# A change to a kernel

A Trainium2 kernel in raw Bass. Each change is traced through the code before it is run; then its result is given, and at the end why.

## The inputs

From the reference program:

~~~python
kernel_name = 'mk_adaln_ffn_d1_seqx_r4_19da4c'
_drawn_inputs = setup_inputs
def setup_inputs(seed: int=0):
    np.random.seed(seed)
    _w = jnp.asarray
    def _rec_inputs():
        import jax
        import jax.numpy as jnp
        _rk = jax.random.key(seed)
        x = -7.109e-05 + 0.9999 * jax.random.normal(jax.random.fold_in(_rk, 1), (32, 64, 512), jnp.float32)
        _lenS = 64 - jax.random.randint(jax.random.fold_in(_rk, 7), (32,), 0, max(1, 64 // 4) + 1, jnp.int32)
        _lenS2 = 64 - jax.random.randint(jax.random.fold_in(_rk, 8), (32,), 0, max(1, 64 // 4) + 1, jnp.int32)
        itok_B_1_198 = jax.random.randint(jax.random.fold_in(_rk, 11), (32,), 1, 199, jnp.int32)
        return (x, itok_B_1_198)
    x, itok_B_1_198 = _rec_inputs()
    def _L0_cond_setup():
        import jax, jax.numpy as jnp
        import numpy as np
        B, C, T = (128, 64, 512)
        S, D = (200, 64)
        key = jax.random.key(seed)
        k1, k2, k3 = jax.random.split(key, 3)
        x = jax.random.normal(k1, (B, C, T), dtype=jnp.float32)
        conditions = jax.random.randint(k2, (B,), 0, S, dtype=jnp.int64)
        weights = jax.random.normal(k3, (S, C, D), dtype=jnp.float32) / jnp.sqrt(jnp.float32(C))
        return {'x': x, 'conditions': conditions, 'weights': weights}
    _L0_cond_all = _L0_cond_setup()
    _L0_cond_in = {k: v for k, v in _L0_cond_all.items() if k in ('weights',)}
    del _L0_cond_all
    def _L0_ffn_setup():
        import jax, jax.numpy as jnp
        import numpy as np
        HID = 512
        N_EXP = 32
        F_EXP = 192
        TOP_K = 6
        F_SH = 384
        B, S = (1, 256)
        key = jax.random.key(seed)
        ks = jax.random.split(key, 8)
        s = 0.02
        return {'hidden_states': jax.random.normal(ks[0], (B, S, HID), dtype=jnp.float32), 'gate_w': jax.random.normal(ks[1], (HID, N_EXP), dtype=jnp.float32) * s, 'wg': jax.random.normal(ks[2], (N_EXP, HID, F_EXP), dtype=jnp.float32) * s, 'wu': jax.random.normal(ks[3], (N_EXP, HID, F_EXP), dtype=jnp.float32) * s, 'wd': jax.random.normal(ks[4], (N_EXP, F_EXP, HID), dtype=jnp.float32) * s, 'sg': jax.random.normal(ks[5], (HID, F_SH), dtype=jnp.float32) * s, 'su': jax.random.normal(ks[6], (HID, F_SH), dtype=jnp.float32) * s, 'sd': jax.random.normal(ks[7], (F_SH, HID), dtype=jnp.float32) * s}
    _L0_ffn_all = _L0_ffn_setup()
    _L0_ffn_in = {k: v for k, v in _L0_ffn_all.items() if k in ('gate_w', 'wg', 'wu', 'wd', 'sg', 'su', 'sd')}
    del _L0_ffn_all
    return {'x': x, 'itok_B_1_198': itok_B_1_198, 'L0_cond_weights': _L0_cond_in['weights'], 'L0_ffn_gate_w': _L0_ffn_in['gate_w'], 'L0_ffn_wg': _L0_ffn_in['wg'], 'L0_ffn_wu': _L0_ffn_in['wu'], 'L0_ffn_wd': _L0_ffn_in['wd'], 'L0_ffn_sg': _L0_ffn_in['sg'], 'L0_ffn_su': _L0_ffn_in['su'], 'L0_ffn_sd': _L0_ffn_in['sd']}
def setup_inputs(seed=0):
    import zlib
    import numpy as np
    out = dict(_drawn_inputs(seed))
    spreads = {}
    factors = {'L0_ffn_gate_w': 5.004, 'L0_ffn_wg': 4.595, 'L0_ffn_wu': 4.495, 'L0_ffn_wd': 4.503}
    for name, (base, spread) in spreads.items():
        noise = np.random.default_rng([zlib.crc32(name.encode()), seed]).standard_normal(out[name].shape)
        drawn = base * np.exp(spread * noise) if base else spread * noise
        out[name] = jnp.asarray(drawn.astype(out[name].dtype))
    for name, factor in factors.items():
        out[name] = (out[name] * factor).astype(out[name].dtype)
    return out
~~~

## The kernel

This version passes the check below. Parts that the changes do not touch are left out, as marked.

~~~python
import concourse.bass as bass
from concourse import mybir
from contextlib import ExitStack
def adaln_moe_kernel(
    nc: bass.Bass,
    x: bass.AP,
    conditions: bass.AP,
    cond_weights: bass.AP,
    gate_w: bass.AP,
    wg: bass.AP,
    wu: bass.AP,
    wd: bass.AP,
# ... lines 13 to 16 left out
):
# ... lines 18 to 25 left out
    ds = bass.ds
    P = 128
    B, C, H = x.shape
    S = cond_weights.shape[0]
    E, _, F = wg.shape
    FS = sg.shape[1]
    T = B * C
    NT = T // P
    HC = H // P
    FC = 2
    FP = F // FC
    SC = FS // P
    TOPK = 6
    TILES = T * TOPK // P + E
    ROW = H + E
    GT = 4
    NG = NT // GT
    STEPS = NG * SC
    RING = 4
    SPLIT_AHEAD = 2
    WGU, WD = HC * 2 * F, FC * H
# ... lines 47 to 53 stand in the diff
    EQUAL_ABOVE = 16.635532
    rows_d = nc.dram_tensor("rows", [T + P, ROW], fp32).ap()
    sums_d = [nc.dram_tensor(f"sum{n}", [T + P, H], fp32).ap() for n in range(2)]
    x_v = x.rearrange("(i b) c t -> (b c) i t", b=2)
    out_v = out.rearrange("(i b) c t -> (b c) i t", b=2)
    sums_v = [s[0:T, :].rearrange("(i p) t -> p i t", p=P) for s in sums_d]
    ctx = ExitStack()
    with ctx:
        def sb(name, shape, dt=fp32):
            return ctx.enter_context(nc.sbuf_tensor(name, shape, dt))
        def sem(name):
            return ctx.enter_context(nc.semaphore(name))
        SGU, SD, HID = HC * 2 * FS, SC * H, SC * GT * P
        arena = sb("arena", [P, 2 * (HC * T + SGU + SD + HID)], fp32r)
        def region(at, n):
            return arena[:, at:at + n]
        at = 0
        yT = [region(at + n * HC * T, HC * T).rearrange("p (c t) -> p c t", c=HC) for n in range(2)]
        at += 2 * HC * T
        sgu_at = at
        sgu = [region(at + n * SGU, SGU).rearrange("p (c f) -> p c f", c=HC) for n in range(2)]
        at += 2 * SGU
        sd_at = at
        sdw = [region(at + n * SD, SD).rearrange("p (c h) -> p c h", c=SC) for n in range(2)]
        at += 2 * SD
        hid = [region(at + n * HID, HID).rearrange("p (c t) -> p c t", c=SC) for n in range(2)]
        ring = region(0, RING * 2 * (WGU + WD)).rearrange("p (r s n) -> p r s n", r=RING, s=2)
        at = RING * 2 * (WGU + WD)
        rowT = [region(at + n * 2 * H, 2 * H).rearrange("p (b c t) -> p b c t", b=2, c=HC) for n in range(2)]
        at += 4 * H
        assert sgu_at < at <= sd_at
        at = sd_at
        actT = [arena[0:FP, at + n * 2 * FC * P:at + (n + 1) * 2 * FC * P]
                .rearrange("p (b c t) -> p b c t", b=2, c=FC) for n in range(2)]
        raw = sb("raw", [P, 2 * (WGU + WD)])
        raw_sgu = raw[:, 0:SGU].rearrange("p (c f) -> p c f", c=HC)
        raw_sd = raw[:, SGU:SGU + SD].rearrange("p (c h) -> p c h", c=SC)
        raw_ring = raw.rearrange("p (r n) -> p r n", r=2)
        x_sb = sb("x_sb", [P, 2, GT, H])
        y_sb = sb("y_sb", [P, 4, H])
        s_sum = y_sb[:, 0:2, :]
        result = [y_sb[:, s, :] for s in range(UNROLL)]
        yT_whole = sb("yT_whole", [P, 2, HC, P])
        mix = sb("mix", [P, NT, P])
        cond_sb = sb("cond_sb", [1, B], i32)
        gate = sb("gate", [P, HC, E])
        hid_f = sb("hid_f", [P, 2, GT * P])
        zeros = sb("zeros", [P, ROW])
        row = sb("row", [P, UNROLL, ROW])
        mix_flat = mix[:, :, :].rearrange("p i d -> p (i d)")
        hots_at = TOPK * NT * E // 2
        chosen = mix_flat[:, 0:hots_at].bitcast(bf16).rearrange("p (k i e) -> p k i e", k=TOPK, i=NT)
# ... lines 106 to 115 left out
        slot_k = sb("slot_k", [P, TOPK, NT])
        slot_i = sb("slot_i", [P, TOPK, NT], i32)
        slot_part_i = sb("slot_part_i", [P, 2, TOPK, NT], i32)
        slot_part = sb("slot_part", [P, 2, TOPK, NT])
        hots = sb("hots", [P, 2, HOTS, 2, P], fp32r)
        before = sb("before", [P, P], bf16)
# ... lines 122 to 130 left out
        iota_j = sb("iota_j", [P, P])
        token_no = sb("token_no", [P, NT])
        reached = sb("reached", [E, P], bf16)
        tile_expert = sb("tile_expert", [P, 1 + TILES])
        tile_expert_i = sb("tile_expert_i", [1, TILES], i32)
        to_split = sb("to_split", [1, 2, TILES])
        to_split_i = sb("to_split_i", [1, TILES], i32)
        found = sb("found", [P, TILES])
        spare = sb("spare", [P, TILES])
        slot_token = sb("slot_token", [P, TILES], i32)
        from_idx = [sb(f"from_idx{s}", [P, 1], i32) for s in range(UNROLL)]
        to_idx = [sb(f"to_idx{s}", [P, 1], i32) for s in range(UNROLL)]
        hot = sb("hot", [P, E])
        weight = sb("weight", [P, 2])
        act_sb = sb("act_sb", [P, 2, F])
        bank = [ctx.enter_context(nc.psum_tensor(f"bank{i}", [P, 512], fp32)) for i in range(8)]
        Y_PS, YT_PS, LOGIT_PS = (bank[0], bank[1]), (bank[2], bank[3]), (bank[4], bank[5])
        RANK_PS, SMALL_PS, EXPERT_PS, SLOT_PS = bank[5], bank[6], bank[6], bank[5]
        SG_PS, SU_PS, SD_PS = (bank[0], bank[1]), (bank[2], bank[3]), (bank[4], bank[7])
# ... lines 150 to 156 stand in the diff
        experts_loaded = sem("experts_loaded")
        mix_zero = sem("mix_zero")
        pool_c = sem("pool_c")
        consts = sem("consts")
        zeros_set = sem("zeros_set")
        y_done = sem("y_done")
        y_copied = sem("y_copied")
        yT_done = sem("yT_done")
        yT_whole_set = sem("yT_whole_set")
        yT_hi_set = sem("yT_hi_set")
        yT_lo_set = sem("yT_lo_set")
        shared_hi_set = sem("shared_hi_set")
        shared_lo_set = sem("shared_lo_set")
        logits_done = sem("logits_done")
        logits_copied = sem("logits_copied")
        y_stored = [sem(f"y_stored{n}") for n in range(4)]
        dve_c = sem("dve_c")
        ranked = sem("ranked")
        scored = sem("scored")
        mask_set = sem("mask_set")
        combine_set = sem("combine_set")
        rank_done = sem("rank_done")
        count_done = sem("count_done")
        tiles_set = sem("tiles_set")
        first_done = sem("first_done")
# ... lines 182 to 188 stand in the diff
        combine_stored = sem("combine_stored")
        sg_done = sem("sg_done")
        su_done = sem("su_done")
        s_silu_set = sem("s_silu_set")
        hid_set = sem("hid_set")
        hid_hi_set = sem("hid_hi_set")
        hid_lo_set = sem("hid_lo_set")
        sd_done = sem("sd_done")
        s_sum_set = sem("s_sum_set")
        s_stored = [sem(f"s_stored{n}") for n in range(2)]
        from_idx_set = sem("from_idx_set")
        to_idx_set = sem("to_idx_set")
# ... lines 201 to 227 left out
        def over_tiles(engine, step):
            for s in range(UNROLL):
                step(0, s)
            with engine.Fori(1, LAST) as q:
                for s in range(UNROLL):
                    step(q, s)
            for s in range(UNROLL):
                step(LAST, s)
        def tile(q, s):
            q, s = q + s // UNROLL, s % UNROLL
            return q * UNROLL + s, q, s
        def first(j, n):
            return isinstance(j, int) and j < n
        def exists(j):
# ... lines 242 to 260 stand in the diff
                split = [region(sgu_at + part * SGU + n, size) for part in range(2)]
            else:
                split = [region(sd_at + part * SD + n - SGU, size) for part in range(2)]
            return raw[:, n:n + size], split[0], split[1]
        def gate_up_parts(e):
            return expert_parts(e, P, 0, WGU)
        def down_parts(e):
            return expert_parts(e, FP, WGU, WD)
        def expert_parts(e, p, n, size):
            return (raw_ring[0:p, ds(e % 2, 1), n:n + size].rearrange("p r n -> p (r n)"),
                    ring[0:p, ds(e % RING, 1), 0, n:n + size].rearrange("p r n -> p (r n)"),
                    ring[0:p, ds(e % RING, 1), 1, n:n + size].rearrange("p r n -> p (r n)"))
        @block.sync
        def _(sp):
            def load_x(g):
                sp.dma_start(x_sb[:, g % 2, :, :], x_v[:, GT * g:GT * g + GT, :]).then_inc(x_in[g % 2], 16)
# ... lines 277 to 282 stand in the diff
            sp.dma_start(raw_sd[:, :, :], sd.rearrange("(c p) h -> p c h", p=P)).then_inc(shared_in, 16)
            for i in range(NT):
                sp.wait_ge(y_copied, i + 1)
                sp.dma_start(rows_d[i * P:(i + 1) * P, 0:H], y_sb[:, i % 4, :]).then_inc(y_stored[i % 4], 16)
                if i % GT == GT - 1:
                    sp.wait_ge(y_done, i + 1)
                    load_x((i // GT + 2) % NG)
            sp.wait_ge(zeros_set, 1)
            sp.dma_start(rows_d[T:T + P, :], zeros[:, :]).then_inc(inits_stored, 16)
            sp.dma_start(sums_d[0][T:T + P, :], zeros[:, 0:H]).then_inc(inits_stored, 16)
            sp.dma_start(sums_d[1][T:T + P, :], zeros[:, 0:H]).then_inc(inits_stored, 16)
            sp.dma_start(sums_v[1], zeros[:, 0:H].rearrange("p (o h) -> p o h", o=1).to_broadcast([P, NT, H]))\
                .then_inc(inits_stored, 16)
            def load_expert(e, s):
                gu = raw_ring[:, s, 0:WGU].rearrange("p (c f) -> p c f", c=HC)
                down = raw_ring[0:FP, s, WGU:WGU + WD].rearrange("p (c h) -> p c h", c=FC)
                sp.dma_start(gu[:, :, 0:F], wg[ds(e, 1)].rearrange("e (c p) f -> p (e c) f", p=P))\
                    .then_inc(expert_in[s], 16)
                sp.dma_start(gu[:, :, F:2 * F], wu[ds(e, 1)].rearrange("e (c p) f -> p (e c) f", p=P))\
                    .then_inc(expert_in[s], 16)
                sp.dma_start(down, wd[ds(e, 1)].rearrange("e (c p) h -> p (e c) h", p=FP))\
                    .then_inc(expert_in[s], 16)
            sp.wait_ge(shared_lo_set, len(SHARED_PIECES))
            for e in range(2):
                load_expert(e, e)
            for e in range(2):
                sp.wait_ge(expert_in[e], 3 * 16)
                sp.sem_inc(experts_loaded, 1)
            for g in range(NG):
                for i in range(GT * g, GT * g + GT):
                    sp.wait_ge(s_sum_set, i + 1)
                    sp.dma_start(sums_d[0][i * P:(i + 1) * P, :], s_sum[:, i % 2, :]).then_inc(s_stored[i % 2], 16)
                if g < NG - 2:
                    load_x(g + 2)
                if g == 1:
                    sp.wait_ge(combine_set, 1)
                    sp.dma_start(rows_d[0:T, H:ROW].rearrange("(i p) e -> p i e", p=P), combine)\
                        .then_inc(combine_stored, 16)
            with sp.Fori(1, E // 2) as q:
                for s in range(2):
                    sp.wait_ge(gu_lo_set, q * 2 + s - 1)
                    sp.wait_ge(d_lo_set, q * 2 + s - 1)
                    load_expert(q * 2 + s, s)
                    sp.wait_ge(expert_in[s], (q + 1) * (3 * 16))
                    sp.sem_inc(experts_loaded, 1)
            for n in range(2):
                sp.wait_ge(added[n], 16 * (TILES // 2))
            sp.wait_ge(d_lo_set, E)
            def load_sums(g):
                if g >= 2:
                    sp.wait_ge(out_stored[g % 2], 16 * (g // 2))
                second = raw_ring[:, g % 2, 0:GT * H].rearrange("p (i h) -> p i h", h=H)
                sp.dma_start(x_sb[:, g % 2, :, :], sums_v[0][:, GT * g:GT * g + GT, :]).then_inc(sums_in[g % 2], 16)
                sp.dma_start(second, sums_v[1][:, GT * g:GT * g + GT, :]).then_inc(sums_in[g % 2], 16)
            load_sums(0)
            load_sums(1)
            for g in range(NG):
                sp.wait_ge(total_set, g + 1)
                sp.dma_start(out_v[:, GT * g:GT * g + GT, :], x_sb[:, g % 2, :, :]).then_inc(out_stored[g % 2], 16)
                if g + 2 < NG:
                    load_sums(g + 2)
            for n in range(2):
                sp.wait_ge(out_stored[n], 16 * NG // 2)
        @block.gpsimd
        def _(pool):
            nc.gpsimd.memset(mix[:, :, :], 0.0).then_inc(mix_zero, 1)
            nc.gpsimd.memset(ident[:, :], 0.0).then_inc(pool_c, 1)
            nc.gpsimd.memset(ones[:, :], 1.0).then_inc(pool_c, 1)
# ... lines 351 to 357 stand in the diff
            for to, pattern, base, down in (
                    (iota_e, [[1, E]], 0, 0), (iota_j, [[1, P]], 0, 0),
                    (token_no, [[P, NT]], 1, 1), (steps, [[P, T // P - 1]], P, 0),
# ... lines 361 to 366 stand in the diff
            pool.wait_ge(combine_stored, 16)
            pool.wait_ge(inits_stored, 16 * 4)
            def gather(q, s):
                j, q, s = tile(q, s)
                if not first(j, UNROLL):
                    pool.wait_ge(rowT_done, j - UNROLL + 1)
                    pool.wait_ge(weight_set, j - UNROLL + 1)
                    pool.sem_inc(slots_freed, 1)
                nc.gpsimd.tensor_copy(from_idx[s][:, :], slot_token[:, ds(j, 1)]).then_inc(from_idx_set, 1)
                pool.wait_ge(from_idx_set, j + 1)
                pool.sem_inc(gathers_begun, 1)
# ... lines 378 to 380 left out
            def scatter(q, s):
# ... lines 382 to 385 left out
                nc.gpsimd.tensor_copy(to_idx[s][:, :], slot_token[:, ds(j, 1)]).then_inc(to_idx_set, 1)
# ... lines 387 to 389 left out
                pool.indirect_dma_start(
                    out=sums_d[s % 2], out_offset=bass.IndirectOffsetOnAxis(ap=to_idx[s][:, 0:1], axis=0),
                    in_=result[s], in_offset=None, compute_op=ALU.add).then_inc(added[s % 2], 16)
            def step(q, s):
                j = q * UNROLL + s
                if exists(j + UNROLL):
                    gather(q, s + UNROLL)
                if not first(j, LAG):
                    scatter(q, s - LAG)
            for j in range(UNROLL):
                gather(0, j)
            for s in range(2):
                pool.wait_ge(s_stored[s], 16 * NT // 2)
            over_tiles(pool, step)
            for s in range(UNROLL - LAG, UNROLL):
# ... lines 405 to 411 stand in the diff
                    .then_inc(yT_hi_set, 1)
            for i in range(NT):
                act.wait_ge(y_done, i + 1)
                if i >= 4:
                    act.wait_ge(y_stored[i % 4], 16 * (i // 4))
                    act.wait_ge(yT_done, i - 3)
# ... lines 418 to 424 stand in the diff
            yT_high(NT - 1)
            act.wait_ge(ranked, NT)
            nc.scalar.activation(score, logit, ACT.Sigmoid).then_inc(scored, 1)
            for n in range(STEPS):
                g, f = n // SC, n % SC
                act.wait_ge(sg_done, n + 1)
                if n >= 2:
                    act.wait_ge(hid_lo_set, n - 1)
                nc.scalar.activation(hid_f[:, n % 2, :], SG_PS[n % 2][:, :], ACT.Silu).then_inc(s_silu_set, 1)
                act.wait_ge(hid_set, n + 1)
                if g >= 1:
                    act.wait_ge(sd_done, GT * g)
                nc.scalar.copy(hid[0][:, f, :], hid_f[:, n % 2, :]).then_inc(hid_hi_set, 1)
            def gate_up_high(e):
                whole, hi, _ = gate_up_parts(e)
                nc.scalar.copy(hi, whole).then_inc(gu_hi_set, 1)
            def down_high(e):
                whole, hi, _ = down_parts(e)
                nc.scalar.copy(hi, whole).then_inc(d_hi_set, 1)
            act.wait_ge(su_done, STEPS)
# ... lines 445 to 449 left out
            for s in range(2):
                act.wait_ge(s_stored[s], 16 * NT // 2)
            def rowT_high(q, s):
# ... lines 453 to 456 left out
                nc.scalar.copy(rowT[0][:, s % 2, :, :], XT_PS[s % 2].rearrange("p (c t) -> p c t", c=HC))\
# ... lines 458 to 472 left out
            def step(q, s):
# ... lines 474 to 485 left out
                e = act.value_load(to_split_i[0:1, ds(j, 1)], min_val=0, max_val=E - 1)
# ... lines 487 to 502 left out
        @block.vector
        def _(dve):
            chain = [0]
            def link(ins):
                chain[0] += 1
                ins.then_inc(dve_c, 1)
                dve.wait_ge(dve_c, chain[0])
            def subtract(lo, whole, hi):
                return nc.vector.tensor_tensor(lo, whole, hi.bitcast(fp32), ALU.subtract)
            def transposed(i):
                dve.wait_ge(yT_done, i + 1)
                if i >= 2:
# ... lines 515 to 520 stand in the diff
            def rank_experts(i):
                dve.wait_ge(logits_done, i + 1)
                nc.vector.tensor_scalar(logit[:, i, :], LOGIT_PS[i % 2][:, 0:E], EQUAL_ABOVE, None, ALU.min)\
                    .then_inc(logits_copied, 1)
                dve.wait_ge(logits_copied, i + 1)
                link(nc.vector.max(best[:, i, :], logit[:, i, :]))
                nc.vector.max_index(best_i[:, i, :], best[:, i, :], logit[:, i, :]).then_inc(ranked, 1)
# ... lines 528 to 539 stand in the diff
            dve.wait_ge(consts, 7)
            for k in range(TOPK):
                hot_k = nc.vector.tensor_tensor(
                    chosen[:, k, :, :], iota_e[:, :].rearrange("p (o e) -> p o e", o=1).to_broadcast([P, NT, E]),
                    best_f[:, :, k:k + 1].to_broadcast([P, NT, E]), ALU.is_equal)
            link(hot_k)
            at = chosen[:, 0, :, :]
            for k in range(1, TOPK):
                to = mask[:, :, :] if k == TOPK - 1 else msum[:, k % 2, :, :]
                adds = nc.vector.tensor_tensor(to, at, chosen[:, k, :, :], ALU.add)
                if k == TOPK - 1:
                    adds.then_inc(mask_set, 1)
                else:
                    link(adds)
                at = to
            def count_tiles():
                dve.wait_ge(count_done, 1)
                link(nc.vector.tensor_copy(count[:, :], SMALL_PS[0:E, 0:1]))
                link(nc.vector.tensor_scalar(steps_lt[:, :], steps[:, :], count[:, 0:1], None, ALU.is_lt))
                link(nc.vector.tensor_reduce(count[:, :], steps_lt[:, :], AX, ALU.add))
                link(nc.vector.tensor_scalar(tiles_f[:, :], count[:, :], 1.0, None, ALU.add))
                nc.vector.tensor_copy(tiles_b[:, :], tiles_f[:, 0:1].to_broadcast([E, P])).then_inc(tiles_set, 1)
            def first_tiles():
                dve.wait_ge(first_done, 1)
                link(nc.vector.tensor_copy(first_col[:, :], SMALL_PS[0:E, 1:2]))
                link(nc.vector.tensor_copy(first_row[:, :], SMALL_PS[:, 32:32 + E]))
                nc.vector.tensor_scalar(reached[:, :], iota_j[0:E, :], first_col[:, 0:1], None, ALU.is_ge)\
                    .then_inc(first_copied, 1)
                dve.wait_ge(rank_done, 1)
                link(nc.vector.scalar_tensor_tensor(
                    slot, first_row[:, :].rearrange("p (o e) -> p o e", o=1).to_broadcast([P, NT, E]), float(P),
                    RANK_PS.rearrange("p (i e) -> p i e", e=E), ALU.mult, ALU.add))
            def slots_of_choices():
                for k in range(TOPK):
                    link(nc.vector.tensor_tensor(picked[:, :, :], chosen[:, k, :, :], slot, ALU.mult))
                    link(nc.vector.tensor_reduce(slot_k[:, k, :], picked[:, :, :], AX, ALU.add))
                link(nc.vector.tensor_copy(slot_i[:, :, :], slot_k[:, :, :]))
# ... lines 577 to 583 stand in the diff
                link(nc.vector.tensor_scalar(tile_expert[:, 1:1 + TILES], EXPERT_PS[:, 64:64 + TILES], -1.0, None,
                                             ALU.add))
                link(nc.vector.tensor_copy(tile_expert_i[:, :], tile_expert[0:1, 1:1 + TILES]))
                link(nc.vector.tensor_tensor(to_split[:, 0, :], tile_expert[0:1, 1:1 + TILES],
                                             tile_expert[0:1, 0:TILES], ALU.subtract))
                link(nc.vector.scalar_tensor_tensor(to_split[:, 1, :], tile_expert[0:1, 1:1 + TILES],
                                                    float(E - SPLIT_AHEAD), to_split[:, 0, :], ALU.is_lt, ALU.mult))
                link(nc.vector.scalar_tensor_tensor(to_split[:, 0, :], tile_expert[0:1, 1:1 + TILES],
                                                    float(SPLIT_AHEAD), to_split[:, 1, :], ALU.add, ALU.mult))
                nc.vector.tensor_copy(to_split_i[:, :], to_split[:, 0, :]).then_inc(tables_set, 1)
            def weights():
                dve.wait_ge(scored, 1)
                dve.wait_ge(mask_set, 1)
                link(nc.vector.tensor_tensor(score, mask[:, :, :], score, ALU.mult))
                link(nc.vector.tensor_reduce(wsum[:, :], score, AX, ALU.add))
                link(nc.vector.tensor_scalar(wsum[:, :], wsum[:, :], 1e-20, None, ALU.add))
                link(nc.vector.reciprocal(wrec[:, :], wsum[:, :]))
                nc.vector.tensor_tensor(combine, score, wrec[:, :].rearrange("p (i o) -> p i o", o=1)
# ... lines 602 to 625 stand in the diff
                g, f = n // SC, n % SC
                dve.wait_ge(s_silu_set, n + 1)
# ... lines 628 to 644 stand in the diff
            link(nc.vector.tensor_copy(found[:, :], SLOT_PS[:, 0:TILES]))
            link(nc.vector.scalar_tensor_tensor(spare[:, :], found[:, :], 0.0, spare[:, :], ALU.is_equal, ALU.mult))
            nc.vector.scalar_tensor_tensor(slot_token[:, :], found[:, :], -1.0, spare[:, :],
                                           ALU.add, ALU.add).then_inc(slots_set, 1)
            def gate_up_low(e):
                dve.wait_ge(gu_hi_set, e + 1)
                whole, hi, lo = gate_up_parts(e)
                subtract(lo, whole, hi).then_inc(gu_lo_set, 1)
            def down_low(e):
# ... lines 654 to 662 stand in the diff
                if not first(j, 2):
                    dve.wait_ge(act_set, j - 1)
                if not first(j, 1):
                    dve.wait_ge(weight_set, j)
                nc.vector.scalar_tensor_tensor(
                    hot[:, :], iota_e[:, :], tile_expert[:, ds(j + 1, 1)], row[:, s, H:ROW],
                    ALU.is_equal, ALU.mult, accum_out=weight[:, s % 2:s % 2 + 1]).then_inc(weight_set, 1)
            def rowT_low(q, s):
                j, q, s = tile(q, s)
                dve.wait_ge(rowT_hi_set, j + 1)
                subtract(rowT[1][:, s % 2, :, :], XT_PS[s % 2].rearrange("p (c t) -> p c t", c=HC),
                         rowT[0][:, s % 2, :, :]).then_inc(rowT_lo_set, 1)
            split_at = {}
            def to_split_at(j):
                return dve.value_load(to_split_i[0:1, ds(j, 1)], min_val=0, max_val=E - 1)
            def actT_low(q, s):
                j, q, s = tile(q, s)
                dve.wait_ge(actT_hi_set, j + 1)
                subtract(actT[1][:, s % 2, :, :], AT_PS[s % 2][0:FP, 0:FC * P].rearrange("p (c t) -> p c t", c=FC),
# ... lines 682 to 711 left out
            for g in range(NG):
                dve.wait_ge(sums_in[g % 2], 32 * (g // 2 + 1))
                second = raw_ring[:, g % 2, 0:GT * H].rearrange("p (i h) -> p i h", h=H)
                nc.vector.tensor_tensor(x_sb[:, g % 2, :, :], x_sb[:, g % 2, :, :], second, ALU.add)\
                    .then_inc(total_set, 1)
        @block.tensor
        def _(pe):
            def three_passes(out_ps, operands):
                terms = [(st[a], mv[b]) for st, mv in operands for a, b in ((0, 0), (0, 1), (1, 0))]
                for n, (st, mv) in enumerate(terms):
                    last = nc.tensor.matmul(out_ps, st, mv, start=(n == 0), stop=(n == len(terms) - 1))
                return last
            def y_transposes(i):
# ... lines 725 to 727 left out
                for c in range(HC):
                    last = nc.tensor.transpose(YT_PS[i % 2][:, c * P:(c + 1) * P], y_sb[:, i % 4, c * P:(c + 1) * P],
                                               ident[:, :])
                last.then_inc(yT_done, 1)
            def logits(i):
                pe.wait_ge(yT_whole_set, i + 1)
                if i >= 2:
                    pe.wait_ge(logits_copied, i - 1)
                for c in range(HC):
                    last = nc.tensor.matmul(LOGIT_PS[i % 2][:, 0:E], yT_whole[:, i % 2, c, :], gate[:, c, :],
                                            start=(c == 0), stop=(c == HC - 1))
                last.then_inc(logits_done, 1)
# ... lines 740 to 749 stand in the diff
                nc.tensor.matmul(Y_PS[i % 2][:, :], mix[:, i, :], x_sb[:, i // GT % 2, i % GT, :],
                                 start=True, stop=True).then_inc(y_done, 1)
                if i >= 1:
                    y_transposes(i - 1)
                if i >= 2:
                    logits(i - 2)
            y_transposes(NT - 1)
# ... lines 757 to 762 stand in the diff
                                            start=(i == 0), stop=(i == NT - 1))
                last.then_inc(count_done, 1)
                nc.tensor.matmul(RANK_PS[:, :], before[:, :], mask[:, :, :].rearrange("p i e -> p (i e)"),
                                 start=True, stop=False)
                for i in range(NT - 1):
                    last = nc.tensor.matmul(RANK_PS[:, (i + 1) * E:NT * E], ones[:, :],
                                            mask[:, i:i + 1, :].to_broadcast([P, NT - 1 - i, E]),
                                            start=False, stop=(i == NT - 2))
                last.then_inc(rank_done, 1)
            def first_tiles():
                pe.wait_ge(tiles_set, 1)
                nc.tensor.matmul(SMALL_PS[0:E, 1:2], before[0:E, 0:E], tiles_b[:, 0:1], start=True, stop=True)
                nc.tensor.matmul(SMALL_PS[:, 32:32 + E], tiles_b[:, :], before[0:E, 0:E], start=True, stop=True)\
                    .then_inc(first_done, 1)
            def experts_of_tiles():
# ... lines 778 to 799 stand in the diff
                    if i >= 2:
                        pe.wait_ge(s_sum_set, i - 1)
                    t = i % GT
# ... lines 803 to 820 stand in the diff
            pe.wait_ge(slots_set, 1)
            def expert_of(j):
                return pe.value_load(tile_expert_i[0:1, ds(j, 1)], min_val=0, max_val=E - 1)
            def row_transposes(q, s):
                j, q, s = tile(q, s)
                pe.wait_ge(row_in[s], (q + 1) * 16)
                if not first(j, 2):
                    pe.wait_ge(rowT_lo_set, j - 1)
                for c in range(HC):
                    last = nc.tensor.transpose(XT_PS[s % 2][:, c * P:(c + 1) * P], row[:, s, c * P:(c + 1) * P],
                                               ident[:, :])
                last.then_inc(rowT_done, 1)
            def gate_and_up(q, s, e):
# ... lines 834 to 838 left out
                three_passes(GU_PS[s % 2][:, 0:2 * F], [
                    ([r[:, s % 2, c, :] for r in rowT],
                     [ring[:, ds(e % RING, 1), part, c * 2 * F:(c + 1) * 2 * F].rearrange("p r f -> p (r f)")
                      for part in range(2)]) for c in range(HC)]).then_inc(gu_done, 1)
            def down(q, s, e):
# ... lines 844 to 848 left out
                three_passes(D_PS[s % 2][:, :], [
                    ([a[:, s % 2, c, :] for a in actT],
                     [ring[0:FP, ds(e % RING, 1), part, WGU + c * H:WGU + (c + 1) * H].rearrange("p r h -> p (r h)")
                      for part in range(2)]) for c in range(FC)]).then_inc(down_done, 1)
            def act_transposes(q, s):
# ... lines 854 to 857 left out
                for c in range(FC):
                    last = nc.tensor.transpose(AT_PS[s % 2][0:FP, c * P:(c + 1) * P],
                                               act_sb[:, s % 2, c * FP:(c + 1) * FP], ident[:, :])
                last.then_inc(actT_done, 1)
# ... lines 862 to 897 left out
~~~

## The check

Each version is built for the chip and then run in the instruction-level simulator with its race detector on. The run must end, and the outputs must be finite and agree with the reference within bounds. A version can fail by a data race, a semaphore race, a deadlock, NaN or inf, wrong values, a read of memory that it has not written, or a refusal by the build. The simulator fills memory that was never written with NaN and refuses most reads of bytes that still belong to an earlier tile.

## Change 1, to the kernel above

~~~diff
--- before.py
+++ after.py
@@ -47,7 +47,6 @@
     UNROLL = 4
     LAST = TILES // UNROLL - 1
     LAG = 2
-    AT_ONCE = 8
     HOTS = 4
     SETS = TOPK * NT // HOTS
     HOT_STEP = STEPS - TOPK
@@ -150,7 +149,7 @@
         XT_PS, GU_PS, AT_PS, D_PS = ((bank[2 * n], bank[2 * n + 1]) for n in range(4))
         cond_in = sem("cond_in")
         x_in = [sem(f"x_in{n}") for n in range(2)]
-        mix_in = [sem(f"mix_in{n}") for n in range(2)]
+        mix_in = [sem(f"mix_in{n}") for n in range(NG)]
         gate_in = sem("gate_in")
         shared_in = sem("shared_in")
         expert_in = [sem(f"expert_in{n}") for n in range(2)]
@@ -182,7 +181,9 @@
         first_copied = sem("first_copied")
         expert_done = sem("expert_done")
         tables_set = sem("tables_set")
-        hots_set = sem("hots_set")
+        slot_part_set = sem("slot_part_set")
+        place_hots_set = sem("place_hots_set")
+        tile_hots_set = sem("tile_hots_set")
         found_done = sem("found_done")
         slots_set = sem("slots_set")
         inits_stored = sem("inits_stored")
@@ -242,19 +243,18 @@
             return not isinstance(j, int) or 0 <= j < TILES
         def adds_before(q, s):
             return q * 2 + s // 2
-        def load_mix(engine, half):
+        def load_mix(engine, groups):
             engine.wait_ge(mix_zero, 1)
             engine.wait_ge(cond_in, 16)
-            with engine.Fori(0, B // 2 // AT_ONCE) as n:
+            for g in groups:
                 _, which = nc.values_load_multi_w_load_instructions(
-                    cond_sb[0:1, ds(n * AT_ONCE + half * (B // 2), AT_ONCE)], engines=[engine.engine],
-                    min_val=0, max_val=S - 1)
+                    cond_sb[0:1, g * 2 * GT:(g + 1) * 2 * GT], engines=[engine.engine], min_val=0, max_val=S - 1)
                 for k, c in enumerate(which):
-                    i, h = n * (AT_ONCE // 2) + half * (NT // 2) + k // 2, k % 2
-                    engine.dma_start(mix[h * C:(h + 1) * C, ds(i, 1), h * C:(h + 1) * C],
-                                     cond_weights[ds(c, 1)].rearrange("s c d -> c s d")).then_inc(mix_in[half], 16)
+                    i, h = GT * g + k // 2, k % 2
+                    engine.dma_start(mix[h * C:(h + 1) * C, i, h * C:(h + 1) * C],
+                                     cond_weights[ds(c, 1)].rearrange("s c d -> (s c) d")).then_inc(mix_in[g], 16)
         SHARED_PIECES = [(n, min(512, SGU + SD - n)) for n in range(0, SGU + SD, 512)]
-        SHARED_FROM = NT - len(SHARED_PIECES)
+        SHARED_FROM = NT - 1 - len(SHARED_PIECES)
         def shared_piece(n, size):
             assert n + size <= SGU or n >= SGU
             if n < SGU:
@@ -277,6 +277,7 @@
             sp.dma_start(cond_sb[:, :], conditions.rearrange("(o b) -> o b", o=1)).then_inc(cond_in, 16)
             load_x(0)
             sp.dma_start(gate[:, :, :], gate_w.rearrange("(c p) e -> p c e", p=P)).then_inc(gate_in, 16)
+            sp.wait_ge(mix_in[0], 16 * 2 * GT)
             load_x(1)
             sp.dma_start(raw_sgu[:, :, 0:FS], sg.rearrange("(c p) f -> p c f", p=P)).then_inc(shared_in, 16)
             sp.dma_start(raw_sgu[:, :, FS:2 * FS], su.rearrange("(c p) f -> p c f", p=P)).then_inc(shared_in, 16)
@@ -351,7 +352,7 @@
             pool.wait_ge(pool_c, 2)
             nc.gpsimd.affine_select(out=ident[:, :], in_=ident[:, :], compare_op=ALU.not_equal, fill=1.0,
                                     base=0, pattern=[[-1, P]], channel_multiplier=1).then_inc(consts, 1)
-            load_mix(pool, 1)
+            load_mix(pool, range(1, NG, 2))
             nc.gpsimd.affine_select(out=before[:, :], in_=ones[:, :], compare_op=ALU.is_gt, fill=0.0,
                                     base=0, pattern=[[1, P]], channel_multiplier=-1).then_inc(consts, 1)
             nc.gpsimd.memset(zeros[:, :], 0.0).then_inc(zeros_set, 1)
@@ -361,6 +362,20 @@
                     (spare, [[0, TILES]], T + 1, 1)):
                 nc.gpsimd.iota(to[:, :], pattern=pattern, base=base, channel_multiplier=down,
                                allow_small_or_imprecise_dtypes=True).then_inc(consts, 1)
+            for n, size in SHARED_PIECES:
+                whole, hi, lo = shared_piece(n, size)
+                pool.wait_ge(shared_hi_set, n // 512 + 1)
+                nc.gpsimd.tensor_tensor(lo, whole, hi.bitcast(fp32), ALU.subtract).then_inc(shared_lo_set, 1)
+            pool.wait_ge(slot_part_set, 1)
+            for n in range(SETS):
+                k, part = n // (NT // HOTS), n % (NT // HOTS)
+                if n >= 2:
+                    pool.wait_ge(found_done, n - 1)
+                for h in range(HOTS):
+                    i = part * HOTS + h
+                    last = nc.gpsimd.tensor_scalar(hots[:, n % 2, h, 0, :], iota_j[:, :], slot_part[:, 0, k, i:i + 1],
+                                                   None, ALU.is_equal)
+                last.then_inc(place_hots_set, 1)
             pool.wait_ge(slots_set, 1)
             for n in range(4):
                 pool.wait_ge(y_stored[n], 16 * NT // 4)
@@ -405,7 +420,7 @@
                 scatter(LAST, s)
         @block.scalar
         def _(act):
-            load_mix(act, 0)
+            load_mix(act, range(0, NG, 2))
             def yT_high(i):
                 act.wait_ge(yT_whole_set, i + 1)
                 nc.scalar.copy(yT[0][:, :, i * P:(i + 1) * P], yT_whole[:, i % 2, :, :])\
@@ -418,7 +433,7 @@
                 nc.scalar.copy(y_sb[:, i % 4, :], Y_PS[i % 2][:, :]).then_inc(y_copied, 1)
                 if i >= 1:
                     yT_high(i - 1)
-                if i >= SHARED_FROM:
+                if SHARED_FROM <= i < SHARED_FROM + len(SHARED_PIECES):
                     act.wait_ge(shared_in, 48)
                     whole, hi, _ = shared_piece(*SHARED_PIECES[i - SHARED_FROM])
                     nc.scalar.copy(hi, whole).then_inc(shared_hi_set, 1)
@@ -515,6 +530,7 @@
                     dve.wait_ge(logits_done, i - 1)
                 nc.vector.tensor_copy(yT_whole[:, i % 2, :, :], YT_PS[i % 2].rearrange("p (c t) -> p c t", c=HC))\
                     .then_inc(yT_whole_set, 1)
+            def yT_low(i):
                 dve.wait_ge(yT_hi_set, i + 1)
                 subtract(yT[1][:, :, i * P:(i + 1) * P], yT_whole[:, i % 2, :, :], yT[0][:, :, i * P:(i + 1) * P])\
                     .then_inc(yT_lo_set, 1)
@@ -528,12 +544,9 @@
             for i in range(NT):
                 transposed(i)
                 if i >= 1:
+                    yT_low(i - 1)
                     rank_experts(i - 1)
-                if i >= SHARED_FROM:
-                    piece = i - SHARED_FROM
-                    dve.wait_ge(shared_hi_set, piece + 1)
-                    whole, hi, lo = shared_piece(*SHARED_PIECES[piece])
-                    subtract(lo, whole, hi).then_inc(shared_lo_set, 1)
+            yT_low(NT - 1)
             rank_experts(NT - 1)
             dve.wait_ge(ranked, NT)
             link(nc.vector.tensor_copy(best_f[:, :, :], best_i[:, :, :]))
@@ -577,7 +590,7 @@
                 nc.vector.tensor_scalar(slot_part_i[:, 0, :, :], slot_i[:, :, :], P - 1, None, ALU.bitwise_and)
                 link(nc.vector.tensor_scalar(slot_part_i[:, 1, :, :], slot_i[:, :, :], P.bit_length() - 1, None,
                                              ALU.logical_shift_right))
-                link(nc.vector.tensor_copy(slot_part[:, :, :, :], slot_part_i[:, :, :, :]))
+                nc.vector.tensor_copy(slot_part[:, :, :, :], slot_part_i[:, :, :, :]).then_inc(slot_part_set, 1)
             def tables():
                 dve.wait_ge(expert_done, 1)
                 nc.vector.memset(tile_expert[:, 0:1], -1.0)
@@ -602,24 +615,24 @@
                                         .to_broadcast([P, NT, E]), ALU.mult).then_inc(combine_set, 1)
             def one_hots(k, part):
                 n = k * (NT // HOTS) + part
+                dve.wait_ge(slot_part_set, 1)
                 if n >= 2:
                     dve.wait_ge(found_done, n - 1)
                 for h in range(HOTS):
                     i = part * HOTS + h
-                    nc.vector.tensor_scalar(hots[:, n % 2, h, 0, :], iota_j[:, :], slot_part[:, 0, k, i:i + 1],
-                                            None, ALU.is_equal)
                     last = nc.vector.tensor_scalar(hots[:, n % 2, h, 1, :], iota_j[:, :], slot_part[:, 1, k, i:i + 1],
                                                    token_no[:, i:i + 1], ALU.is_equal, ALU.mult)
-                last.then_inc(hots_set, 1)
+                last.then_inc(tile_hots_set, 1)
             between = {1: [count_tiles], 2: [first_tiles], 3: [slots_of_choices], 4: [tables, weights]}
-            def add_x(g):
-                dve.wait_ge(x_in[g % 2], 16 * (NG // 2 + g // 2 + 1))
-                for i in range(GT * g, GT * g + GT):
-                    dve.wait_ge(sd_done, i + 1)
-                    if i >= 2:
-                        dve.wait_ge(s_stored[i % 2], 16 * (i // 2))
-                    nc.vector.tensor_tensor(s_sum[:, i % 2, :], SD_PS[i % 2][:, :], x_sb[:, g % 2, i % GT, :],
-                                            ALU.add).then_inc(s_sum_set, 1)
+            def add_x(i):
+                g = i // GT
+                if i % GT == 0:
+                    dve.wait_ge(x_in[g % 2], 16 * (NG // 2 + g // 2 + 1))
+                dve.wait_ge(sd_done, i + 1)
+                if i >= 2:
+                    dve.wait_ge(s_stored[i % 2], 16 * (i // 2))
+                nc.vector.tensor_tensor(s_sum[:, i % 2, :], SD_PS[i % 2][:, :], x_sb[:, g % 2, i % GT, :],
+                                        ALU.add).then_inc(s_sum_set, 1)
             for n in range(4):
                 dve.wait_ge(y_stored[n], 16 * NT // 4)
             for n in range(STEPS):
@@ -628,17 +641,18 @@
                 dve.wait_ge(su_done, n + 1)
                 nc.vector.tensor_tensor(hid_f[:, n % 2, :], hid_f[:, n % 2, :], SU_PS[n % 2][:, :],
                                         ALU.mult).then_inc(hid_set, 1)
-                k = n - HOT_STEP
-                if k >= 0:
+                k = n + 1 - HOT_STEP
+                if 0 <= k < TOPK:
                     one_hots(k, 0)
                     one_hots(k, 1)
                 if f == 0 and g >= 1:
-                    add_x(g - 1)
-                if k >= 0:
+                    for i in range(GT * (g - 1), GT * g):
+                        add_x(i)
+                dve.wait_ge(hid_hi_set, n + 1)
+                subtract(hid[1][:, f, :], hid_f[:, n % 2, :], hid[0][:, f, :]).then_inc(hid_lo_set, 1)
+                if 0 <= k < TOPK:
                     for part in range(2, NT // HOTS):
                         one_hots(k, part)
-                dve.wait_ge(hid_hi_set, n + 1)
-                subtract(hid[1][:, f, :], hid_f[:, n % 2, :], hid[0][:, f, :]).then_inc(hid_lo_set, 1)
                 for routing in between.get(n, []):
                     routing()
             dve.wait_ge(found_done, SETS)
@@ -654,9 +668,12 @@
                 dve.wait_ge(d_hi_set, e + 1)
                 whole, hi, lo = down_parts(e)
                 subtract(lo, whole, hi).then_inc(d_lo_set, 1)
+            for i in range(NT - GT, NT - 2):
+                add_x(i)
             gate_up_low(0)
+            add_x(NT - 2)
             down_low(0)
-            add_x(NG - 1)
+            add_x(NT - 1)
             def weigh(q, s):
                 j, q, s = tile(q, s)
                 dve.wait_ge(row_in[s], (q + 1) * 16)
@@ -740,10 +757,9 @@
             pe.wait_ge(consts, 1)
             pe.wait_ge(gate_in, 16)
             for i in range(NT):
-                if i % (NT // 2) == 0:
-                    pe.wait_ge(mix_in[i // (NT // 2)], 16 * (B // 2))
                 if i % GT == 0:
                     g = i // GT
+                    pe.wait_ge(mix_in[g], 16 * 2 * GT)
                     pe.wait_ge(x_in[g % 2], 16 * (g // 2 + 1))
                 if i >= 2:
                     pe.wait_ge(y_copied, i - 1)
@@ -757,6 +773,7 @@
             logits(NT - 2)
             logits(NT - 1)
             def count_and_rank():
+                pe.wait_ge(consts, 7)
                 pe.wait_ge(mask_set, 1)
                 for i in range(NT):
                     last = nc.tensor.matmul(SMALL_PS[0:E, 0:1], mask[:, i, :], ones[:, 0:1],
@@ -778,22 +795,19 @@
                 pe.wait_ge(first_copied, 1)
                 nc.tensor.matmul(EXPERT_PS[:, 64:64 + TILES], ones[0:E, :], reached[:, :], start=True, stop=True)\
                     .then_inc(expert_done, 1)
-            def find_tokens(k):
-                for part in range(NT // HOTS):
-                    n = k * (NT // HOTS) + part
-                    pe.wait_ge(hots_set, n + 1)
-                    for h in range(HOTS):
-                        last = nc.tensor.matmul(SLOT_PS[:, 0:TILES], hots[:, n % 2, h, 0, :], hots[:, n % 2, h, 1, :],
-                                                start=(n == 0 and h == 0), stop=(n == SETS - 1 and h == HOTS - 1))
-                    last.then_inc(found_done, 1)
-            def shared_gate_up(n):
+            def find_tokens(k, part):
+                n = k * (NT // HOTS) + part
+                pe.wait_ge(place_hots_set, n + 1)
+                pe.wait_ge(tile_hots_set, n + 1)
+                for h in range(HOTS):
+                    last = nc.tensor.matmul(SLOT_PS[:, 0:TILES], hots[:, n % 2, h, 0, :], hots[:, n % 2, h, 1, :],
+                                            start=(n == 0 and h == 0), stop=(n == SETS - 1 and h == HOTS - 1))
+                last.then_inc(found_done, 1)
+            def shared_product(n, ps, at, done):
                 g, f = n // SC, n % SC
-                if n >= 2:
-                    pe.wait_ge(hid_set, n - 1)
-                for ps, at, done in ((SG_PS, 0, sg_done), (SU_PS, FS, su_done)):
-                    three_passes(ps[n % 2][:, :], [
-                        ([w[:, c, at + f * P:at + (f + 1) * P] for w in sgu],
-                         [y[:, c, g * GT * P:(g + 1) * GT * P] for y in yT]) for c in range(HC)]).then_inc(done, 1)
+                three_passes(ps[n % 2][:, :], [
+                    ([w[:, c, at + f * P:at + (f + 1) * P] for w in sgu],
+                     [y[:, c, g * GT * P:(g + 1) * GT * P] for y in yT]) for c in range(HC)]).then_inc(done, 1)
             def shared_down(g):
                 pe.wait_ge(hid_lo_set, SC * (g + 1))
                 for i in range(GT * g, GT * g + GT):
@@ -803,18 +817,26 @@
                     three_passes(SD_PS[i % 2][:, :], [
                         ([h[:, f, t * P:(t + 1) * P] for h in hid], [w[:, f, :] for w in sdw])
                         for f in range(SC)]).then_inc(sd_done, 1)
-            pe.wait_ge(yT_lo_set, NT)
             pe.wait_ge(shared_lo_set, len(SHARED_PIECES))
-            pe.wait_ge(consts, 7)
             between = {1: count_and_rank, 2: first_tiles, 3: experts_of_tiles}
             for n in range(STEPS):
-                shared_gate_up(n)
+                k = n - HOT_STEP
+                if n % SC == 0:
+                    pe.wait_ge(yT_lo_set, GT * (n // SC + 1))
+                if n >= 2:
+                    pe.wait_ge(hid_set, n - 1)
+                shared_product(n, SG_PS, 0, sg_done)
+                if k >= 0:
+                    find_tokens(k, 0)
+                    find_tokens(k, 1)
+                shared_product(n, SU_PS, FS, su_done)
+                if k >= 0:
+                    find_tokens(k, 2)
+                    find_tokens(k, 3)
                 if n % SC == 0 and n > 0:
                     shared_down(n // SC - 1)
                 if n in between:
                     between[n]()
-                if n >= HOT_STEP:
-                    find_tokens(n - HOT_STEP)
             shared_down(NG - 1)
             pe.wait_ge(s_sum_set, NT)
             pe.wait_ge(tables_set, 1)
~~~

### Trace

1. The diff in order.
   - AT_ONCE goes.
   - mix_in grows from 2 to NG semaphores.
   - hots_set becomes slot_part_set, place_hots_set and tile_hots_set.
   - load_mix is unrolled by group.
   - SHARED_FROM drops by one.
   - SP waits on mix_in[0] before load_x(1).
   - Pool takes groups 1 and 3, the shared low parts, and half of `hots`.
   - ACT takes groups 0 and 2 and a bounded piece test.
   - DVE splits yT_low out of transposed, loses the shared pieces, moves one-hots a step earlier and splits add_x per tile.
   - PE moves waits for mix_in, consts and yT_lo_set, and places find_tokens between the products.

2. Constants: T=2048, NT=16, HC=4, SC=3, NG=4, STEPS=12, HOTS=4, SETS=24, HOT_STEP=6. SGU=3072 and SD=1536, so there are 9 shared pieces and SHARED_FROM=6.

3. load_mix. For g=0 the slice of cond_sb is 0:8, and for g=3 it is 24:32. With k=0..7, i=4g+k//2, so g=3 gives tiles 12..15 with h 0 and 1. Each group makes 8 DMAs of 16, which is 128 = `16 * 2 * GT`. Only one engine increments each mix_in[g], and every wait asks for the full 128, so partial DMA counts cannot satisfy it. Both sides of the DMA are [64,64]. The memset is covered by `engine.wait_ge(mix_zero, 1)`. Sixteen loaded values per engine now sit in straight code instead of eight in a loop; the Trainium skill does not say what that costs in registers.

4. Can SP's new wait close a cycle? mix_in[0] comes from ACT, which needs mix_zero (Pool's first instruction) and cond_in (an earlier SP DMA). load_x(0) and the gate load precede the wait. No cycle.

5. Shared pieces. ACT copies piece i-6 at i=6..14, and shared_in 48 is loaded by SP before its store loop. Pool waits `shared_hi_set, n // 512 + 1`, values 1..9, then subtracts SBUF from SBUF; no PSUM is involved. load_expert overwrites raw only after shared_lo_set 9, which implies both readers are finished. PE also waits for 9 before reading sgu and sdw. Pool issues its two groups, zeros and all iotas before this loop, so nothing that ACT's loop needs sits behind it.

6. yT_low is delayed by one tile. Could transposed(i) overwrite yT_whole[i%2] too soon? The readers of tile i-2 are PE logits (`logits_done, i - 1` is waited), ACT yT_high(i-2), and DVE yT_low(i-2). The last ran in DVE trip i-1, having waited yT_hi_set i-1, so ACT's read is over; DVE's own read is covered by the `logits_copied` wait in rank_experts(i-2), which follows it in that trip. For i=2: yT_low(0) ran in trip 1. The last one, yT_low(15), waits yT_hi_set 16 from ACT's yT_high(15) after its loop, which needs yT_whole_set 16, already given. ACT reaches `ranked` only afterwards. No cycle.

7. The removed `yT_lo_set, NT` wait. At n=0 PE now asks for 4, at n=3 for 8, at n=6 for 12, at n=9 for 16. Product g reads columns of tiles 4g..4g+3, so the counts match. Did the old wait also guard banks? SG uses banks 0 and 1, formerly Y_PS; SU uses 2 and 3, formerly YT_PS. Before n=0 PE has run logits(15), which waited yT_whole_set 16, so DVE has read both YT banks. For Y_PS, bank 0 (tile 14) is covered by piece 8, which ACT copies after y_copied 15. Bank 1 (tile 15) depends on y_transposes(15), whose waits are left out; however, DVE's yT_whole 16 follows the transpose that consumes y_sb tile 15, so the copy must precede it. Banks 4 and 5 with logits are not written until mask_set or n=3.

8. consts 7 moves into count_and_rank, at n=1, the first use of `before` and `ones` on PE after ident. Earlier PE use of ident keeps `consts, 1`. The products at n=0 and 1 use no constant.

9. Pool's one-hots read iota_j, which Pool's iota wrote with no Pool wait of its own. Is that an unordered read? consts counts two affine_selects plus five iotas = 7; DVE waits 7 before `chosen`, and only later increments slot_part_set, which Pool waits for. The chain orders it, and slot_part too. Plane 0 of hots is Pool's, plane 1 DVE's, so their writes are disjoint.

10. hots reuse. Set n waits found_done n-1, meaning set n-2 has been consumed; PE waits place and tile counts n+1 before reading. Both producers hold the same bound.

11. DVE and PE by hand.
    - DVE step 5: k=0, sets 0 and 1 need no found_done; slot_part_set was given in step 3. After hid_lo_set 6, set 2 waits found_done 1.
    - PE step 6: hid_set 5 is met, SG runs, find(0,0) and find(0,1) use sets 0 and 1, releasing sets 2 and 3 on DVE. SU runs; find(0,2) and find(0,3) follow, then shared_down(1) needs hid_lo_set 6, already given.
    - DVE step 6: su_done 7, sets 4 and 5 wait found_done 3 and 4, given before shared_down. add_x(4..7) then feeds s_sum_set to PE's i=6 and 7.
    - DVE step 9 waits found_done 15 and 16, given by PE step 9 ahead of shared_down(2).
    - Last: DVE step 10 makes sets 20..23; its tail waits 21 and 22, given by PE step 11 with hid_set 10 met. DVE step 11 has k=6, skipped; PE reaches 24.

12. SLOT_PS and RANK_PS share bank 5. RANK is read by DVE's first_tiles in step 2, far before tile_hots_set 1. SG's own accumulation lies in banks 0 and 1, so interleaved find matmuls clear nothing of it.

13. add_x tail. Tiles 12 and 13 run before gate_up_low(0); PE's shared_down(3) needs hid_lo_set 12 and, for i=14, s_sum_set 13. gate_up_low waits gu_hi_set 1, which the passing order already met with only 12 sums, so it does not need sums 13 or 14. Then 14 and 15 follow. x_in[1] reaches 64 = 16*(2+1+1) through loads 1,3,1,3; the wait at tile 12 covers all four tiles. The order of increments is still 0..15.

14. Riskiest new access: Pool's unwaited read of iota_j and its writes into hots, closed by `dve.wait_ge(consts, 7)` ahead of slot_part_set and by `pool.wait_ge(found_done, n - 1)`. No fault followed from the printed lines; the remaining doubt is in the builder accepting the unrolled value loads and Pool's fp32r comparisons. The forecast is that the version passes.

Verdict before the run: it passes the check (chance of passing: 83 in 100).

### Result

The version passed the check.

## Why change 1 passed

A near version deadlocked:

~~~text
DeadlockException: Deadlock detected!
simulate(): machine quiescent with 54 timeline(s) still parked — deadlock:
  core 0 I-117: parked on SemWait { wait: SyncWait { sync_type: semaphore, id: 156, ant_name: Some("s_sum_set"), wait_mode: sem_ge_imm, wait_value: Some(1), wait_reg: None }, receive_overhead_ns: 0 }
  core 0 I-1243: parked on SemWait { wait: SyncWait { sync_type: semaphore, id: 155, ant_name: Some("sd_done"), wait_mode: sem_ge_imm, wait_value: Some(4), wait_reg: None }, receive_overhead_ns: 8 }
[cut]
~~~

From that version to this one:

~~~diff
--- before.py
+++ after.py
@@ -646,9 +646,9 @@
                     one_hots(k, 0)
                     one_hots(k, 1)
-                dve.wait_ge(hid_hi_set, n + 1)
-                subtract(hid[1][:, f, :], hid_f[:, n % 2, :], hid[0][:, f, :]).then_inc(hid_lo_set, 1)
                 if f == 0 and g >= 1:
                     for i in range(GT * (g - 1), GT * g):
                         add_x(i)
+                dve.wait_ge(hid_hi_set, n + 1)
+                subtract(hid[1][:, f, :], hid_f[:, n % 2, :], hid[0][:, f, :]).then_inc(hid_lo_set, 1)
                 if 0 <= k < TOPK:
                     for part in range(2, NT // HOTS):
~~~

The place that could most easily have broken is the DVE order at `n = 3` (`g = 1`, `f = 0`). `add_x(0)` to `add_x(3)` stand before `dve.wait_ge(hid_hi_set, n + 1)`.

ACT raises hid_hi_set to 4 only after `act.wait_ge(sd_done, GT * g)`, that is sd_done 4. PE's shared_down(0) finishes tiles 0 and 1 freely. For tile 2 it runs `pe.wait_ge(s_sum_set, i - 1)`, which asks for 1. Only `add_x(0)` supplies that.

In the near version the hid_hi_set wait came first. DVE waited for ACT, ACT for PE's fourth sd_done, and PE for DVE's first sum: a closed cycle.

The message fits. The message names no engine. The sd_done 4 wait of I-1243 fits ACT: the only other printed wait for that value is DVE's in `add_x(3)`, which DVE reaches only after the first sum. The s_sum_set 1 wait of I-117 is PE's or SP's `sp.wait_ge(s_sum_set, i + 1)`. The DVE wait is in the cut part.

With the adds first, sd_done 1 and 2 release `add_x(0)` and `add_x(1)`, PE finishes tiles 2 and 3, and ACT proceeds. The kernel before the change also ran `add_x(g - 1)` ahead of this wait. The deciding rule comes from the code: no engine may wait on something that needs its own later increment. One-hot sets 2 and 3 of each k stay after the hid_lo_set subtract. The check makes no run on the chip.

The trace in hindsight. Step 11 came nearest: its found_done and tile counts recount correctly, and it places "add_x(4..7)" before PE's `i=6 and 7`. But it begins at DVE step 5, never examines `n = 3`, and never brings in ACT's `act.wait_ge(sd_done, GT * g)`. So the cycle that the near version shows was not closed by name. Step 14 put the main risk in Pool's read of iota_j and its hots writes; those orderings hold, yet the nearest failure was the order of add_x and the hid_lo_set subtract. Step 7 rested for bank 1 on left-out waits of y_transposes, and step 13 on the passing order, since ACT's expert copies are left out. The pass settles the doubts in steps 3 and 14 about the unrolled value loads and the Pool comparisons, for build and simulator only.

To carry over. When work is reordered inside one engine's loop, follow each wait placed ahead of an increment through every other engine's waits, starting at the first trip where the conditional work runs (here `n = 3`).
